# A change to a kernel

A Trainium2 kernel in raw Bass. Each change is traced through the code before it is run; then its result is given, and at the end why.

## The inputs

From the reference program:

~~~python
kernel_name = 'mk_adaln_attn_ffn_d1_seqx_r4_1d57a6'
~~~

The reference program's inputs, by name, type and shape:

~~~text
x: float32 [32, 64, 1024]
cond_128: float32 [32, 128]
fside_S_0: float32 [64]
L0_cond_W0: float32 [128, 128]
L0_cond_b0: float32 [128]
L0_cond_W1: float32 [128, 128]
L0_cond_b1: float32 [128]
L0_cond_W2: float32 [128, 8]
L0_cond_b2: float32 [8]
L0_cond_weight: float32 [8, 64, 64, 1]
L0_cond_bias_k: float32 [8, 64]
L0_attn_Wqkv: float32 [1024, 1088]
L0_attn_Wo: float32 [1024, 1024]
L0_cond2_weight: float32 [64, 16, 9]
L0_cond2_c_weight: float32 [64, 128]
L0_ffn_weight: float32 [1024, 1024]
L0_ffn_lora_A: float32 [8, 1024, 16]
L0_ffn_lora_B: float32 [8, 16, 1024]
L0_ffn_gw1: float32 [32, 1024]
L0_ffn_gb1: float32 [32]
L0_ffn_ln_gamma: float32 [32]
L0_ffn_ln_beta: float32 [32]
L0_ffn_gw2: float32 [8, 32]
L0_ffn_gb2: float32 [8]
~~~

## The kernel

This version passes the check below. Parts that the changes do not touch are left out, as marked.

~~~python
from contextlib import ExitStack
import numpy as np
import concourse.bass as bass
from concourse import mybir
F32 = mybir.dt.float32
F32R = mybir.dt.float32r
ALU = mybir.AluOpType
ACT = mybir.ActivationFunctionType
AX = mybir.AxisListType
P = 128
BS, CH, L = 32, 64, 1024
PAIRS = BS // 2
KC = L // P
NH, HD = 32, 32
QKV = NH * HD + 2 * HD
EX = 8
R = 16
GH = 4 * EX
LG = EX * R + GH
TAPS, PH = 9, 8
LP = L // PH
GROUPS = 4
GC = CH // GROUPS
Y_CUT = 416
N_TOK = BS * CH
CAPACITY = int(3.0 * N_TOK / EX)
HALF = 1024
NEG = -1e30
N_COND = 10
COND_ATT = 4
COND_ROWS = 8
COND_AGG = 5
GATE_VAR = 7
GATE_GAP = 24
GATE_STEPS = 29
def wait_past(eng, semaphore, value):
    if not isinstance(value, int) or value > 0:
        eng.wait_ge(semaphore, value)
def build(nc, xt, xp, emb_t, c_w0, c_b0, c_w1, c_b1, c_w2, c_b2, c_w, c_bk, wq, wkv, wo, tab, ident_d,
          conv_w, cw_t, fside, ffn_w, lg_w, lora_b, gate_c, out):
    agg_d = nc.dram_tensor("agg_d", (BS, CH, CH), F32, kind="Internal").ap()
    aggb_d = nc.dram_tensor("aggb_d", (PAIRS, P), F32, kind="Internal").ap()
    ctxb_d = nc.dram_tensor("ctxb_d", (PAIRS, P), F32, kind="Internal").ap()
    x1_d = nc.dram_tensor("x1_d", (PAIRS, P, L), F32, kind="Internal").ap()
    ctx = ExitStack()
    with ctx:
        def sb(name, shape, dt=F32, stack=ctx):
            return stack.enter_context(nc.sbuf_tensor(name, shape, dt))
        def sem(name):
            return ctx.enter_context(nc.semaphore(name))
        weights = ExitStack()
        wq_hi = sb("wq_hi", [P, KC, QKV], F32R, weights)
        wq_lo = sb("wq_lo", [P, KC, QKV], F32R, weights)
        weights.close()
        wd_hi = sb("wd_hi", [P, KC, L], F32R)
        wd_lo = sb("wd_lo", [P, KC, L], F32R)
        wc = sb("wc", [P, GROUPS, 2, P])
        assert 2 * QKV == 2 * L + P
        stage = sb("stage", [P, L])
        x8 = sb("x8", [P, 2 * GROUPS, LP + 1])
        ident = sb("ident", [P, P])
        a_mem = ExitStack()
        early = ExitStack()
        cw_sb = sb("cw_sb", [EX, CH * CH], F32, early)
        agg_sb = sb("agg_sb", [BS, CH * CH], F32, early)
        early.close()
        wo_hi = sb("wo_hi", [P, KC, L], F32R, a_mem)
        wo_lo = sb("wo_lo", [P, KC, L], F32R, a_mem)
        late = ExitStack()
        spare = sb("spare", [P, L], F32, late)
        late.close()
        x_hi = sb("x_hi", [P, KC, P], F32R, a_mem)
        x_lo = sb("x_lo", [P, KC, P], F32R, a_mem)
        tab_sb = sb("tab_sb", [P, NH, CH], F32, a_mem)
        sc = sb("sc", [P, NH, CH], F32, a_mem)
        pt = sb("pt", [P, NH // 2, P], F32, a_mem)
        qt = sb("qt", [P, KC, P], F32, a_mem)
        xt_sb = sb("xt_sb", [P, KC, P], F32, a_mem)
        y = sb("y", [P, L], F32, a_mem)
        bdk = sb("bdk", [P, 2, 4, CH], F32, a_mem)
# ... lines 81 to 100 left out
        att_s = sb("att_s", [BS, 3], F32, a_mem)
        att_t = sb("att_t", [EX, BS], F32, a_mem)
        rows = sb("rows", [BS, 2, CH], F32, a_mem)
        early = ExitStack()
        wsum = sb("wsum", [P, QKV], F32, early)
        wsumk4 = sb("wsumk4", [P, 4, HD], F32, early)
        emb_sb = sb("emb_sb", [P, BS], F32, early)
        cwt_sb = sb("cwt_sb", [P, CH], F32, early)
        wkv_sb = sb("wkv_sb", [P, KC, 2 * HD], F32, early)
        w0_sb = sb("w0_sb", [P, P], F32, early)
        w1_sb = sb("w1_sb", [P, P], F32, early)
        early.close()
        at_hi = sb("at_hi", [P, KC, P], F32R, a_mem)
        at_lo = sb("at_lo", [P, KC, P], F32R, a_mem)
        xres = sb("xres", [P, L], F32, a_mem)
        a_mem.close()
        acc = sb("acc", [P, PAIRS, L])
        x1r = sb("x1r", [P, L])
        ctxb = sb("ctxb", [P, P])
        cv = sb("cv", [P, 2, KC, P])
        cv_hi = sb("cv_hi", [P, 2, KC, P], F32R)
        cv_lo = sb("cv_lo", [P, 2, KC, P], F32R)
        lgw = sb("lgw", [P, KC, LG])
# ... lines 124 to 136 left out
        cnt = sb("cnt", [P, 2, EX])
        allow = sb("allow", [P, 2, EX])
        wmix = sb("wmix", [P, PAIRS, EX])
        ones_c = sb("ones_c", [P, P])
        tmpw = sb("tmpw", [P, 2, EX * R])
        tt_sb = sb("tt_sb", [P, 2, P])
        rows3 = "p a b -> p (a b)"
        places = [stage[:], x8[:].rearrange(rows3)[:, 0:L], sc[:, 0:16, :].rearrange(rows3), sc[:, 16:32, :].rearrange(rows3),
                  pt[:, 0:8, :].rearrange(rows3), pt[:, 8:16, :].rearrange(rows3), xres[:],
                  xt_sb[:].rearrange(rows3), y[:], spare[:]]
        PLACE = [0, 1, 2, 3, 4, 5, 0, 1] + [6, 0, 1, 6, 0, 1, 6, 0] + [0, 7, 9, 8, 0, 7, 9, 8]
        def before_in_place(n):
            return max((m for m in range(n) if PLACE[m] == PLACE[n]), default=None)
        def landed(eng, n):
            eng.wait_ge(ld_stage[PLACE[n]], 16 * (PLACE[:n + 1].count(PLACE[n])))
        slot = [ctx.enter_context(nc.psum_tensor(f"slot{i}", [P, HALF], F32)) for i in range(3)]
        bank6 = ctx.enter_context(nc.psum_tensor("bank6", [P, 512], F32))
        bank7 = ctx.enter_context(nc.psum_tensor("bank7", [P, 512], F32))
        ld_cond, ld_const, ld_late = sem("ld_cond"), sem("ld_const"), sem("ld_late")
        ld_wkv = sem("ld_wkv")
        ld_stage = [sem(f"ld_stage{k}") for k in range(len(places))]
        ld_xt, ld_agg, ld_aggb, ld_xres = sem("ld_xt"), sem("ld_agg"), sem("ld_aggb"), sem("ld_xres")
        st_rows, st_x1 = sem("st_rows"), sem("st_x1")
        zeroed, cond_pe, cond_act, cond_dve = sem("zeroed"), sem("cond_pe"), sem("cond_act"), sem("cond_dve")
        agg_act, agg_dve = sem("agg_act"), sem("agg_dve")
        w_hi_done, w_lo_done, w_sum_done = sem("w_hi_done"), sem("w_lo_done"), sem("w_sum_done")
        wsum_kv, cs_psum, cs_ready = sem("wsum_kv"), sem("cs_psum"), sem("cs_ready")
        wkv_hi_done, wkv_lo_done, kv_ready = sem("wkv_hi_done"), sem("wkv_lo_done"), sem("kv_ready")
        x_hi_ready, x_lo_ready, y_psum, y_ready = sem("x_hi_ready"), sem("x_lo_ready"), sem("y_psum"), sem("y_ready")
        qt_psum, qt_ready, vv_psum = sem("qt_psum"), sem("qt_ready"), sem("vv_psum")
        aggb_picked, bdv_ready = sem("aggb_picked"), sem("bdv_ready")
        score_psum, score_ready, max_ready = sem("score_psum"), sem("score_ready"), sem("max_ready")
        shifted, exp_ready, sum_ready = sem("shifted"), sem("exp_ready"), sem("sum_ready")
        rsum_ready, prob_ready, pt_psum, pt_ready = sem("rsum_ready"), sem("prob_ready"), sem("pt_psum"), sem("pt_ready")
        at_psum, at_hi_ready, at_lo_ready = sem("at_psum"), sem("at_hi_ready"), sem("at_lo_ready")
        wo_psum, x1_ready = sem("wo_psum"), sem("x1_ready")
        ld_b, ld_x8, ld_ctx, ld_x1r, st_out = sem("ld_b"), sem("ld_x8"), sem("ld_ctx"), sem("ld_x1r"), sem("st_out")
        pads_zero, conv_psum, cv_ready = sem("pads_zero"), sem("conv_psum"), sem("cv_ready")
        cv_hi_ready, cv_lo_ready, lg_psum, lg_ready = sem("cv_hi_ready"), sem("cv_lo_ready"), sem("lg_psum"), sem("lg_ready")
        main_psum, acc_ready = sem("main_psum"), sem("acc_ready")
        gate_dve, gate_act, cnt_hot, cnt_psum, wmix_ready = sem("gate_dve"), sem("gate_act"), sem("cnt_hot"), sem("cnt_psum"), sem("wmix_ready")
        routed = sem("routed")
        tmpw_ready, tt_psum, tt_ready, lb_psum, out_ready = sem("tmpw_ready"), sem("tt_psum"), sem("tt_ready"), sem("lb_psum"), sem("out_ready")
        LAST = PAIRS - 1
        flat = "p a b -> p (a b)"
        block = ctx.enter_context(nc.Block())
        @block.sync
        def _(sp):
            sp.dma_start(xt_sb[:], xt[0]).then_inc(ld_xt, 16)
            conds = ((emb_sb[:], emb_t), (w0_sb[:], c_w0), (b01_sb[:, 0:1], c_b0), (w1_sb[:], c_w1),
                     (b01_sb[:, 1:2], c_b1), (w2_sb[:], c_w2), (b2_sb[:], c_b2), (bk_sb[:], c_bk),
                     (cwt_sb[:], cw_t), (fs_sb[:], fside))
            assert len(conds) == N_COND
            for t, s in conds:
                sp.dma_start(t, s).then_inc(ld_cond, 16)
            sp.dma_start(wkv_sb[:], wkv).then_inc(ld_wkv, 16)
            sp.dma_start(ident[:], ident_d).then_inc(ld_const, 16)
            sp.dma_start(cw_sb[:], c_w).then_inc(ld_const, 16)
            def stage_in(n, src):
                m = before_in_place(n)
                if m is not None:
                    sp.wait_ge(w_hi_done, m + 1)
                    sp.wait_ge(w_lo_done, m + 1)
                    if m < KC:
                        sp.wait_ge(w_sum_done, m + 1)
                sp.dma_start(places[PLACE[n]], src).then_inc(ld_stage[PLACE[n]], 16)
            for c in range(KC):
                stage_in(c, wq[c])
            sp.wait_ge(agg_act, 2)
            sp.wait_ge(agg_dve, 2)
            sp.dma_start(agg_d.rearrange("b i o -> b (i o)"), agg_sb[:]).then_inc(st_rows, 16)
            sp.wait_ge(cond_dve, COND_ROWS)
            sp.dma_start(aggb_d.rearrange("n (b o) -> (n b) o", b=2), rows[:, 0, :]).then_inc(st_rows, 16)
            sp.dma_start(ctxb_d.rearrange("n (b o) -> (n b) o", b=2), rows[:, 1, :]).then_inc(st_rows, 16)
            sp.wait_ge(st_rows, 48)
            sp.wait_ge(zeroed, 4)
            def load_agg(n):
                for b in range(2):
                    for r in range(2):
                        sp.dma_start(bdagg[CH * b:CH * b + CH, b, r, :], agg_d[2 * n + b]).then_inc(ld_agg, 16)
                sp.dma_start(aggb[:], aggb_d[n].partition_broadcast(P)).then_inc(ld_aggb, 16)
            load_agg(0)
            for c in range(3):
                stage_in(KC + c, wo[c])
            sp.dma_start(tab_sb[:], tab).then_inc(ld_late, 16)
            def next_x(n):
                sp.wait_ge(y_psum, n)
                sp.dma_start(xt_sb[:], xt[n]).then_inc(ld_xt, 16)
            def next_agg(n):
                sp.wait_ge(vv_psum, n)
                sp.wait_ge(qt_ready, n)
                load_agg(n)
            def residual(n):
                wait_past(sp, st_x1, 16 * n)
                sp.dma_start(xres[:], xp[n]).then_inc(ld_xres, 16)
            def store_x1(n):
                sp.wait_ge(x1_ready, n + 1)
                sp.dma_start(x1_d[n], xres[:]).then_inc(st_x1, 16)
            next_x(1)
            next_agg(1)
            for c in range(3, KC):
                stage_in(KC + c, wo[c])
            next_x(2)
            sp.wait_ge(w_hi_done, 2 * KC)
            sp.wait_ge(w_lo_done, 2 * KC)
            def a_loads(i):
                next_agg(i + 1)
                residual(i - 1)
                next_x(i + 2)
                store_x1(i - 1)
            a_loads(1)
            with sp.Fori(2, LAST - 1) as i:
                a_loads(i)
            next_agg(LAST)
            residual(LAST - 2)
            for c in range(4):
                if c == 1:
                    sp.wait_ge(y_psum, PAIRS)
                if c == 3:
                    sp.wait_ge(qt_psum, PAIRS)
                stage_in(2 * KC + c, ffn_w[c])
            store_x1(LAST - 2)
            residual(LAST - 1)
            def load_x8(n):
                for qi in range(PH):
                    ph, first = (qi + PH // 2) % PH, int(qi < PH // 2)
                    sp.dma_start(x8[GC * qi:GC * qi + GC, :, first:first + LP],
                                 x1_d[n][:, LP * ph:LP * ph + LP].rearrange("(g c) l -> c g l", c=GC)
                                 ).then_inc(ld_x8, 16)
            def load_ctx(n):
                sp.dma_start(ctxb[:], ctxb_d[n].partition_broadcast(P)).then_inc(ld_ctx, 16)
# ... lines 268 to 286 left out
            def b_next(n):
                sp.wait_ge(conv_psum, n)
                load_x8(n)
                sp.wait_ge(cv_ready, n)
                load_ctx(n)
            def b_residual(n):
                sp.wait_ge(acc_ready, n)
                sp.dma_start(x1r[:], x1_d[n]).then_inc(ld_x1r, 16)
# ... lines 295 to 303 left out
        def _(pe):
            def split_product(dst, a_hi, a_lo, b_hi, b_lo, before=lambda c: None):
                for c in range(KC):
                    before(c)
                    for t, (a, b) in enumerate(((a_hi, b_hi), (a_hi, b_lo), (a_lo, b_hi))):
                        at = 0
                        for d in dst:
                            m = pe.matmul(d, a(c), b[:, c, at:at + d.shape[1]],
                                          start=(c == 0 and t == 0), stop=(c == KC - 1 and t == 2))
                            at += d.shape[1]
                return m
            def banks(s):
                return [slot[s][:, 0:512], slot[s][:, 512:1024]]
            pe.wait_ge(ld_cond, 16 * N_COND)
            pe.matmul(bank7[:, 0:BS], w0_sb[:], emb_sb[:], start=True, stop=True).then_inc(cond_pe, 1)
            pe.wait_ge(cond_act, 1)
            pe.matmul(bank7[:, BS:2 * BS], w1_sb[:], h_sb[:, 0, :], start=True, stop=True).then_inc(cond_pe, 1)
            pe.wait_ge(cond_act, 2)
            pe.matmul(bank7[0:BS, 64:64 + EX], h_sb[:, 1, :], w2_sb[:], start=True, stop=True).then_inc(cond_pe, 1)
            pe.wait_ge(cond_dve, COND_ATT)
            pe.wait_ge(ld_const, 32)
            pe.transpose(bank7[0:EX, 128:128 + BS], att[:], ident[0:BS, 0:BS]).then_inc(cond_pe, 1)
            pe.wait_ge(cond_dve, COND_ATT + 1)
            pe.wait_ge(zeroed, 4)
            pe.matmul(bank7[0:BS, 192:192 + CH], att_t[:], bk_sb[:, 0, :], start=True, stop=True)
            pe.matmul(bank7[:, 256:256 + BS], bk_sb[:, :, :].rearrange(flat), att_t[:], start=True, stop=True)
            pe.matmul(bank7[0:BS, 320:320 + CH], ones[0:1, 0:BS], fs_sb[:], start=True, stop=False)
            pe.matmul(bank7[0:BS, 320:320 + CH], emb_sb[:], cwt_sb[:], start=False, stop=True).then_inc(cond_pe, 1)
            for g in range(4):
                if g == 3:
                    pe.wait_ge(agg_act, 1)
                for k in range(2):
                    at = HALF * g + 512 * k
                    m = pe.matmul(slot[g % 3][0:BS, 512 * k:512 * k + 512], att_t[:], cw_sb[:, at:at + 512],
                                  start=True, stop=True)
                m.then_inc(cond_pe, 1)
            def products(n, before=lambda c: None):
                pe.wait_ge(x_hi_ready, n + 1)
                pe.wait_ge(x_lo_ready, n + 1)
                split_product([slot[2][:, 0:Y_CUT], slot[2][:, 512:512 + Y_CUT], bank6[:, 0:QKV - 2 * Y_CUT]],
                              lambda c: x_hi[:, c, :], lambda c: x_lo[:, c, :], wq_hi, wq_lo, before
                              ).then_inc(y_psum, 1)
            def mix_q(n):
                pe.wait_ge(y_ready, n + 1)
                pe.wait_ge(ld_agg, 64 * (n + 1))
                for c in range(KC):
                    if c == 2 * Y_CUT // P:
                        pe.wait_ge(kv_ready, n + 1)
                    pe.matmul(slot[2][:, P * c:P * c + P].rearrange("p (b o) -> p b o", b=2),
                              y[:, P * c:P * c + P], bdagg[:, :, 0, :], start=True, stop=True)
                pe.matmul(bank6[:, 2 * P:3 * P].rearrange("p (b o) -> p b o", b=2), yk4[:, :, :].rearrange(flat),
                          bdagg[:, :, 0, :], start=True, stop=True).then_inc(qt_psum, 1)
            def mix_v(n):
                for b in range(2):
                    m = pe.matmul(bank7[:, HD * b:HD * b + HD], bdagg[:, b, :, :].rearrange(flat), yv[:],
                                  start=True, stop=True)
                m.then_inc(vv_psum, 1)
            def scores(i):
                pe.wait_ge(qt_ready, i + 1)
                for hh in range(2):
                    for c in range(4):
                        for b in range(2):
                            m = pe.matmul(slot[hh][CH * b:CH * b + CH, 256 * c:256 * c + 256],
                                          qt[:, 4 * hh + c, CH * b:CH * b + CH],
                                          bdk[:, b, :, :].rearrange(flat), start=True, stop=True)
                    m.then_inc(score_psum, 1)
            def turn_probs(i):
                for hh in range(2):
                    pe.wait_ge(prob_ready, 2 * i + hh + 1)
                    for k in range(8):
                        h = 16 * hh + 2 * k
                        m = pe.transpose(slot[hh][:, P * k:P * k + P], sc[:, h:h + 2, :].rearrange(flat), ident[:])
                    m.then_inc(pt_psum, 1)
            def attend(i):
                pe.wait_ge(pt_ready, 2 * i + 2)
                pe.wait_ge(bdv_ready, i + 1)
                for b in range(2):
                    for eo in range(2):
                        m = pe.matmul(slot[2][CH * eo:CH * eo + CH, 512 * b:512 * b + 512]
                                      .rearrange("p (c t) -> p c t", c=KC), bdv[:, b, :],
                                      pt[:, eo::2, CH * b:CH * b + CH], start=True, stop=True)
                m.then_inc(at_psum, 1)
            def project(n):
                pe.wait_ge(at_hi_ready, n + 1)
                pe.wait_ge(at_lo_ready, n + 1)
                split_product(banks(1), lambda c: at_hi[:, c, :], lambda c: at_lo[:, c, :], wo_hi, wo_lo
                              ).then_inc(wo_psum, 1)
            def chunk_split(c):
                pe.wait_ge(w_hi_done, c + 1)
                pe.wait_ge(w_lo_done, c + 1)
            pe.wait_ge(agg_act, 2)
            pe.wait_ge(wkv_hi_done, 1)
            pe.wait_ge(wkv_lo_done, 1)
            products(0, chunk_split)
            pe.wait_ge(wsum_kv, 2)
            pe.wait_ge(w_sum_done, KC)
            pe.wait_ge(cond_dve, COND_ROWS)
            for c in range(KC):
                pe.matmul(bank7[:, 128 + c:129 + c], wsum[:, P * c:P * c + P], ones[:, 0:1], start=True, stop=True)
            pe.matmul(bank7[:, 136:137], wsumk4[:, :, :].rearrange(flat), ones[:, 0:1], start=True, stop=True)
            pe.matmul(bank7[:, 160:160 + HD], ones[:], wsum[:, L + HD:QKV], start=True, stop=True
                      ).then_inc(cs_psum, 1)
            mix_q(0)
            pe.wait_ge(cs_ready, 2)
            mix_v(0)
            def pair(i, first=False):
                wait_past(pe, x1_ready, i - 1)
                scores(i)
                wait_past(pe, at_lo_ready, i)
                products(i + 1)
                turn_probs(i)
                mix_q(i + 1)
                if not first:
                    pe.wait_ge(pt_ready, 2 * i + 2)
                    project(i - 1)
                pe.wait_ge(qt_ready, i + 2)
                attend(i)
                mix_v(i + 1)
            pe.wait_ge(agg_dve, 2)
            pair(0, True)
            chunk_split(2 * KC - 1)
            pair(1)
            with pe.Fori(2, LAST) as i:
                pair(i)
            pe.wait_ge(x1_ready, LAST - 1)
            scores(LAST)
            pe.wait_ge(score_ready, 2 * PAIRS)
            project(LAST - 1)
            pe.wait_ge(x1_ready, LAST)
            turn_probs(LAST)
            pe.wait_ge(at_lo_ready, LAST)
            attend(LAST)
            def conv(n):
                pe.wait_ge(ld_x8, 16 * PH * (n + 1))
                for g in range(2 * GROUPS):
                    for s in range(2):
                        m = pe.matmul(slot[0][:, P * g:P * g + P], x8[:, g, s:s + LP], wc[:, g % GROUPS, s, :], start=(s == 0), stop=(s == 1))
                m.then_inc(conv_psum, 1)
            def gate_and_lora(n, u):
                pe.wait_ge(cv_ready, n + 1)
                wait_past(pe, lg_ready, n)
                for c in range(KC):
                    m = pe.matmul(bank6[:, 0:LG], cv[:, u, c, :], lgw[:, c, :], start=(c == 0), stop=(c == KC - 1))
                m.then_inc(lg_psum, 1)
            def dense(n, u):
                pe.wait_ge(cv_hi_ready, n + 1)
                pe.wait_ge(cv_lo_ready, n + 1)
                wait_past(pe, acc_ready, n)
                split_product(banks(1), lambda c: cv_hi[:, u, c, :], lambda c: cv_lo[:, u, c, :], wd_hi, wd_lo
                              ).then_inc(main_psum, 1)
# ... lines 454 to 458 left out
            def two_pairs(i):
                for u in range(2):
                    pe.wait_ge(cv_ready, 2 * i + u + 1)
                    conv(2 * i + u + 1)
                    gate_and_lora(2 * i + u, u)
                    dense(2 * i + u, u)
# ... lines 465 to 475 left out
            pe.wait_ge(lg_ready, PAIRS)
            pe.matmul(bank6[:, 256:256 + 2 * EX], ones_c[:], cnt[:, :, :].rearrange(flat), start=True, stop=True
                      ).then_inc(cnt_psum, 1)
            turned = [bank6, bank7]
            def lora(i, first=False):
                for u in range(2):
                    pe.wait_ge(tmpw_ready, 2 * i + u + 1)
                    pe.transpose(turned[u][:, 0:P], tmpw[:, u, :], ident[:]).then_inc(tt_psum, 1)
                for u in range(2):
                    n = 2 * i + u
                    pe.wait_ge(tt_ready, n + 1)
                    if not first:
                        pe.wait_ge(out_ready, n - 1)
                    for k in range(2):
                        m = pe.matmul(slot[u][:, 512 * k:512 * k + 512], tt_sb[:, u, :],
                                      lb_sb[:, 512 * k:512 * k + 512], start=True, stop=True)
                    m.then_inc(lb_psum, 1)
            pe.wait_ge(acc_ready, PAIRS)
            pe.wait_ge(ld_b, 48)
            lora(0, True)
            with pe.Fori(1, PAIRS // 2) as i:
                lora(i)
        @block.scalar
        def _(act):
            act.wait_ge(ld_xt, 16)
            act.activation(x_hi[:], xt_sb[:], ACT.Copy).then_inc(x_hi_ready, 1)
            act.wait_ge(ld_cond, 16 * N_COND)
            for t in range(2):
                act.wait_ge(cond_pe, t + 1)
                act.activation(h_sb[:, t, :], bank7[:, BS * t:BS * t + BS], ACT.Gelu, bias=b01_sb[:, t:t + 1]
                               ).then_inc(cond_act, 1)
            act.wait_ge(cond_dve, 2)
            act.activation(att[:], att[:], ACT.Exp, bias=att_s[:, 0:1], accum_out=att_s[:, 1:2]).then_inc(cond_act, 1)
            def split_hi(n, dst, c):
                landed(act, n)
                act.activation(dst[:, c, 0:L], places[PLACE[n]], ACT.Copy).then_inc(w_hi_done, 1)
            def x_high(n):
                act.wait_ge(ld_xt, 16 * (n + 1))
                act.activation(x_hi[:], xt_sb[:], ACT.Copy).then_inc(x_hi_ready, 1)
            def y_copy(n):
                act.wait_ge(y_psum, n + 1)
                act.activation(y[:, 0:2 * Y_CUT].rearrange("p (k n) -> p k n", k=2),
                               slot[2][:].rearrange("p (k n) -> p k n", k=2)[:, :, 0:Y_CUT], ACT.Copy
                               ).then_inc(y_ready, 1)
                k_at = L - 2 * Y_CUT
                act.activation(y[:, 2 * Y_CUT:L], bank6[:, 0:k_at], ACT.Copy)
                act.activation(yk4[:], bank6[:, k_at:k_at + HD].unsqueeze(1).to_broadcast([P, 4, HD]), ACT.Copy)
                act.activation(yv[:], bank6[:, k_at + HD:k_at + 2 * HD], ACT.Copy).then_inc(kv_ready, 1)
            def exps(i):
                for hh in range(2):
                    act.wait_ge(shifted, 2 * i + hh + 1)
                    half = sc[:, 16 * hh:16 * hh + 16, :]
                    act.activation(half, half, ACT.Exp).then_inc(exp_ready, 1)
            def pt_copy(i):
                for hh in range(2):
                    act.wait_ge(pt_psum, 2 * i + hh + 1)
                    act.activation(pt[:, 8 * hh:8 * hh + 8, :], slot[hh][:].rearrange("p (h t) -> p h t", h=8),
                                   ACT.Copy).then_inc(pt_ready, 1)
            def at_high(i):
                act.wait_ge(at_psum, i + 1)
                act.activation(at_hi[:, :, :].rearrange("p c (b t) -> p b c t", b=2),
                               slot[2][:].rearrange("p (b c t) -> p b c t", b=2, c=KC), ACT.Copy
                               ).then_inc(at_hi_ready, 1)
            act.wait_ge(ld_wkv, 16)
            act.activation(wq_hi[:, :, L:QKV], wkv_sb[:], ACT.Copy).then_inc(wkv_hi_done, 1)
            for c in range(2):
                split_hi(c, wq_hi, c)
            for g in (0, 2):
                act.wait_ge(cond_pe, COND_AGG + g + 1)
                act.activation(agg_sb[:, HALF * g:HALF * g + HALF], slot[g % 3][0:BS, :], ACT.Copy
                               ).then_inc(agg_act, 1)
            for c in range(2, KC):
                split_hi(c, wq_hi, c)
            y_copy(0)
            x_high(1)
            exps(0)
            act.wait_ge(st_rows, 48)
            for c in range(KC):
                split_hi(KC + c, wo_hi, c)
            y_copy(1)
            pt_copy(0)
            x_high(2)
            at_high(0)
            def pair(i):
                exps(i)
                y_copy(i + 1)
                pt_copy(i)
                x_high(i + 2)
                at_high(i)
            with act.Fori(1, LAST - 1) as i:
                pair(i)
            exps(LAST - 1)
            y_copy(LAST)
            pt_copy(LAST - 1)
            for c in range(4):
                split_hi(2 * KC + c, wd_hi, c)
            at_high(LAST - 1)
            exps(LAST)
            for c in range(4, KC):
                split_hi(2 * KC + c, wd_hi, c)
            pt_copy(LAST)
            at_high(LAST)
            def conv_high(n, u):
                act.wait_ge(cv_ready, n + 1)
                act.activation(cv_hi[:, u, :, :], cv[:, u, :, :], ACT.Copy).then_inc(cv_hi_ready, 1)
            def lg_copy(n):
                act.wait_ge(lg_psum, n + 1)
                wait_past(act, gate_dve, GATE_STEPS * n)
                act.activation(tmp_a[:, bass.ds(n, 1), :], bank6[:, 0:EX * R].unsqueeze(1), ACT.Copy)
                act.activation(g_in[:], bank6[:, EX * R:LG], ACT.Copy).then_inc(lg_ready, 1)
            def gate_parts(n):
                act.wait_ge(gate_dve, GATE_STEPS * n + GATE_VAR)
                act.activation(g_s[:, 2:3], g_s[:, 1:2], ACT.Sqrt).then_inc(gate_act, 1)
                act.wait_ge(gate_dve, GATE_STEPS * n + GATE_GAP)
                act.activation(g_s[:, 5:6], g_s[:, 4:5], ACT.Exp).then_inc(gate_act, 1)
            conv_high(0, 0)
            def two_pairs(i):
                for u in range(2):
                    lg_copy(2 * i + u)
                    wait_past(act, main_psum, 2 * i + u)
                    conv_high(2 * i + u + 1, 1 - u)
                    gate_parts(2 * i + u)
# ... lines 598 to 607 left out
            def turned_copy(i):
                for u in range(2):
                    act.wait_ge(tt_psum, 2 * i + u + 1)
                    wait_past(act, lb_psum, 2 * i)
                    act.activation(tt_sb[:, u, :], turned[u][:, 0:P], ACT.Copy).then_inc(tt_ready, 1)
            turned_copy(0)
            with act.Fori(1, PAIRS // 2) as i:
                turned_copy(i)
        @block.gpsimd
        def _(pool):
            for t, v in ((bdagg, 0.0), (bdk, 0.0), (bdv, 0.0), (ones, 1.0)):
                pool.memset(t[:], v).then_inc(zeroed, 1)
            def x_low(n):
                pool.wait_ge(x_hi_ready, n + 1)
                pool.tensor_tensor(x_lo[:], xt_sb[:], x_hi[:].bitcast(F32), ALU.subtract).then_inc(x_lo_ready, 1)
            x_low(0)
            for c in range(1, KC):
                landed(pool, c)
                if c == 1:
                    landed(pool, 0)
                    before = places[PLACE[0]]
                else:
                    pool.wait_ge(w_sum_done, c)
                    before = wsum[:, 0:L]
                pool.tensor_tensor(wsum[:, 0:L], before, places[PLACE[c]], ALU.add
                                   ).then_inc(w_sum_done, 2 if c == 1 else 1)
            pool.wait_ge(y_psum, 1)
            x_low(1)
            def shift_and_norm(i):
                for t, (ready, op, done) in enumerate(((max_ready, ALU.subtract, shifted), (rsum_ready, ALU.mult, prob_ready))):
                    v = (mx, rs)[t]
                    for hh in range(2):
                        pool.wait_ge(ready, 2 * i + hh + 1)
                        half = sc[:, 16 * hh:16 * hh + 16, :]
                        pool.tensor_tensor(half, half, v[:, 16 * hh:16 * hh + 16].unsqueeze(2)
                                           .to_broadcast([P, 16, CH]), op).then_inc(done, 1)
            with pool.Fori(0, LAST - 1) as i:
                shift_and_norm(i)
                x_low(i + 2)
            shift_and_norm(LAST - 1)
            shift_and_norm(LAST)
            def conv_low(n, u):
                pool.wait_ge(cv_hi_ready, n + 1)
                pool.tensor_tensor(cv_lo[:, u, :, :], cv[:, u, :, :], cv_hi[:, u, :, :].bitcast(F32), ALU.subtract
                                   ).then_inc(cv_lo_ready, 1)
            with pool.Fori(0, PAIRS // 2) as i:
                for u in range(2):
                    conv_low(2 * i + u, u)
            pool.wait_ge(wmix_ready, 1)
            pool.wait_ge(lg_ready, PAIRS)
            def weigh(n, u):
                pool.tensor_tensor(tmpw[:, u, :].rearrange("p (a e r) -> p a e r", a=1, r=R),
                                   tmp_a[:, bass.ds(n, 1), :].rearrange("p a (e r) -> p a e r", r=R),
                                   wmix[:, bass.ds(n, 1), :].unsqueeze(3).to_broadcast([P, 1, EX, R]), ALU.mult
                                   ).then_inc(tmpw_ready, 1)
            weigh(0, 0)
            weigh(1, 1)
            with pool.Fori(1, PAIRS // 2) as i:
                for u in range(2):
                    pool.wait_ge(tt_psum, 2 * i + u - 1)
                    weigh(2 * i + u, u)
        @block.vector
        def _(dve):
            def cond(ins, value):
                ins.then_inc(cond_dve, 1)
                dve.wait_ge(cond_dve, value)
            dve.wait_ge(cond_pe, 3)
            dve.wait_ge(ld_cond, 16 * N_COND)
            cond(dve.tensor_tensor(att[:], bank7[0:BS, 64:64 + EX], b2_sb[:], ALU.add), 1)
            cond(dve.tensor_reduce(att_s[:, 0:1], att[:], AX.X, ALU.max, negate=True), 2)
            dve.wait_ge(cond_act, 3)
            cond(dve.reciprocal(att_s[:, 2:3], att_s[:, 1:2]), 3)
            cond(dve.tensor_scalar(att[:], att[:], att_s[:, 2:3], None, ALU.mult), COND_ATT)
            dve.wait_ge(cond_pe, 4)
            cond(dve.tensor_copy(att_t[:], bank7[0:EX, 128:128 + BS]), COND_ATT + 1)
            dve.wait_ge(cond_pe, COND_AGG)
            dve.tensor_copy(rows[:, 0, :], bank7[0:BS, 192:192 + CH]).then_inc(cond_dve, 1)
            dve.tensor_copy(rows[:, 1, :], bank7[0:BS, 320:320 + CH]).then_inc(cond_dve, 1)
            dve.tensor_copy(aggb_c[:], bank7[:, 256:256 + BS]).then_inc(cond_dve, 1)
            def split_lo(n, dst_hi, dst_lo, c):
                dve.wait_ge(w_hi_done, n + 1)
                dve.tensor_tensor(dst_lo[:, c, 0:L], places[PLACE[n]], dst_hi[:, c, 0:L].bitcast(F32), ALU.subtract
                                  ).then_inc(w_lo_done, 1)
            dve.wait_ge(wkv_hi_done, 1)
            dve.tensor_tensor(wq_lo[:, :, L:QKV], wkv_sb[:], wq_hi[:, :, L:QKV].bitcast(F32), ALU.subtract
                              ).then_inc(wkv_lo_done, 1)
            split_lo(0, wq_hi, wq_lo, 0)
            split_lo(1, wq_hi, wq_lo, 1)
            for g in (1, 3):
                dve.wait_ge(cond_pe, COND_AGG + g + 1)
                dve.tensor_copy(agg_sb[:, HALF * g:HALF * g + HALF], slot[g % 3][0:BS, :]).then_inc(agg_dve, 1)
            for c in range(2, KC):
                split_lo(c, wq_hi, wq_lo, c)
            dve.tensor_reduce(wsum[:, L:QKV], wkv_sb[:].rearrange("p c n -> p n c"), AX.X, ALU.add).then_inc(wsum_kv, 1)
            dve.wait_ge(wsum_kv, 1)
            dve.tensor_copy(wsumk4[:], wsum[:, L:L + HD].unsqueeze(1).to_broadcast([P, 4, HD])).then_inc(wsum_kv, 1)
            dve.wait_ge(cs_psum, 1)
            dve.tensor_copy(cs_q[:], bank7[:, 128:128 + KC + 1]).then_inc(cs_ready, 1)
            dve.tensor_copy(cs_v[:], bank7[:, 160:160 + HD]).then_inc(cs_ready, 1)
            dve.wait_ge(cs_ready, 2)
            def mixed_q(n):
                dve.wait_ge(qt_psum, n + 1)
                dve.wait_ge(ld_aggb, 16 * (n + 1))
                for c in range(KC):
                    dve.scalar_tensor_tensor(out=qt[:, c, :], in0=aggb[:], scalar=cs_q[:, c:c + 1],
                                             in1=slot[2][:, P * c:P * c + P], op0=ALU.mult, op1=ALU.add)
                for j in range(4):
                    q = slice(32 * j, 32 * j + 32)
                    last = dve.scalar_tensor_tensor(
                        out=bdk[q, :, j, :], in0=aggb[q, :].rearrange("p (b k) -> p b k", b=2),
                        scalar=cs_q[q, KC:KC + 1], in1=bank6[q, 2 * P:3 * P].rearrange("p (b k) -> p b k", b=2),
                        op0=ALU.mult, op1=ALU.add)
                last.then_inc(qt_ready, 1)
            def mixed_v(n):
                dve.wait_ge(vv_psum, n + 1)
                dve.tensor_copy(aggb_p[:], aggb_c[:, bass.ds(2 * n, 2)]).then_inc(aggb_picked, 1)
                dve.wait_ge(aggb_picked, n + 1)
                for b in range(2):
                    for r in range(2):
                        q = slice(CH * r, CH * r + CH)
                        last = dve.scalar_tensor_tensor(
                            out=bdv[q, b, HD * r:HD * r + HD], in0=cs_v[q, :], scalar=aggb_p[q, b:b + 1],
                            in1=bank7[q, HD * b:HD * b + HD], op0=ALU.mult, op1=ALU.add)
                last.then_inc(bdv_ready, 1)
# ... lines 732 to 735 left out
            mixed_v(0)
            def softmax_parts(i):
                for hh in range(2):
                    half = sc[:, 16 * hh:16 * hh + 16, :]
                    dve.wait_ge(score_psum, 2 * i + hh + 1)
                    dve.scalar_tensor_tensor(out=half, in0=slot[hh][:].rearrange("p (h k) -> p h k", h=16),
                                             scalar=HD ** -0.5, in1=tab_sb[:, 16 * hh:16 * hh + 16, :],
                                             op0=ALU.mult, op1=ALU.add).then_inc(score_ready, 1)
                    dve.wait_ge(score_ready, 2 * i + hh + 1)
                    dve.tensor_reduce(mx[:, 16 * hh:16 * hh + 16], half, AX.X, ALU.max).then_inc(max_ready, 1)
                for hh in range(2):
                    half = sc[:, 16 * hh:16 * hh + 16, :]
                    dve.wait_ge(exp_ready, 2 * i + hh + 1)
                    dve.tensor_reduce(sm[:, 16 * hh:16 * hh + 16], half, AX.X, ALU.add).then_inc(sum_ready, 1)
                    dve.wait_ge(sum_ready, 2 * i + hh + 1)
                    dve.reciprocal(rs[:, 16 * hh:16 * hh + 16], sm[:, 16 * hh:16 * hh + 16]).then_inc(rsum_ready, 1)
            def residual(n):
                dve.wait_ge(wo_psum, n + 1)
                dve.wait_ge(ld_xres, 16 * (n + 1))
                dve.tensor_tensor(xres[:], slot[1][:], xres[:], ALU.add).then_inc(x1_ready, 1)
            def at_low(i):
                dve.wait_ge(at_hi_ready, i + 1)
                split = "p c (b t) -> p b c t"
                dve.tensor_tensor(at_lo[:, :, :].rearrange(split, b=2),
                                  slot[2][:].rearrange("p (b c t) -> p b c t", b=2, c=KC),
                                  at_hi[:, :, :].bitcast(F32).rearrange(split, b=2), ALU.subtract
                                  ).then_inc(at_lo_ready, 1)
            softmax_parts(0)
            for c in range(KC):
                split_lo(KC + c, wo_hi, wo_lo, c)
            mixed_q(1)
            at_low(0)
            mixed_v(1)
            with dve.Fori(1, LAST - 1) as i:
                softmax_parts(i)
                mixed_q(i + 1)
                residual(i - 1)
                at_low(i)
                mixed_v(i + 1)
            softmax_parts(LAST - 1)
            mixed_q(LAST)
            dve.memset(x8[0:CH, :, 0:1], 0.0)
            dve.memset(x8[CH:P, :, LP:LP + 1], 0.0).then_inc(pads_zero, 1)
            for c in range(4):
                split_lo(2 * KC + c, wd_hi, wd_lo, c)
            residual(LAST - 2)
            at_low(LAST - 1)
            mixed_v(LAST)
            softmax_parts(LAST)
            for c in range(4, KC):
                split_lo(2 * KC + c, wd_hi, wd_lo, c)
            residual(LAST - 1)
            at_low(LAST)
            def conv_sum(n, u):
                dve.wait_ge(conv_psum, n + 1)
                dve.wait_ge(ld_ctx, 16 * (n + 1))
                dve.tensor_tensor(cv[:, u, :, :].rearrange("p c (g t) -> p c g t", t=GC),
                                  slot[0][:].rearrange("p (g c t) -> p c g t", c=PH, t=GC),
                                  ctxb[:].rearrange("p (c g t) -> p c g t", c=1, t=GC)
                                  .to_broadcast([P, KC, 2 * GROUPS, GC]), ALU.add).then_inc(cv_ready, 1)
            def dense_sum(n):
                dve.wait_ge(main_psum, n + 1)
                dve.wait_ge(ld_x1r, 16 * (n + 1))
                dve.tensor_tensor(acc[:, bass.ds(n, 1), :], slot[1][:].unsqueeze(1), x1r[:].unsqueeze(1), ALU.add
                                  ).then_inc(acc_ready, 1)
# ... lines 801 to 807 left out
                def step(ins):
                    steps[0] += 1
                    ins.then_inc(gate_dve, 1)
                    dve.wait_ge(gate_dve, GATE_STEPS * n + steps[0])
# ... lines 812 to 882 left out
def _phased(a):
    return a.reshape(*a.shape[:-1], LP, PH).swapaxes(-1, -2).reshape(a.shape)
def _layout(i):
# ... lines 886 to 896 left out
    a["c_b2"] = np.tile(i["L0_cond_b2"], (BS, 1))
# ... lines 898 to 920 left out
    def in_rows(m):
        return m.reshape(LP, PH, -1)
# ... lines 923 to 926 left out
    a["gate_c"] = np.tile(np.concatenate([i["L0_ffn_gb1"], i["L0_ffn_ln_gamma"], i["L0_ffn_ln_beta"],
# ... lines 928 to 930 left out
def kernel(**inputs):
# ... lines 932 to 936 left out
    for name, a in host.items():
        arrays[f"in_{name}"] = a
        args[name] = nc.dram_tensor(f"in_{name}", a.shape, mybir.dt.from_np(a.dtype), kind="ExternalInput").ap()
    out = nc.dram_tensor("out_0", (PAIRS, P, L), F32, kind="ExternalOutput").ap()
# ... lines 941 to 944 left out
~~~

## The check

Each version is built for the chip and then run in the instruction-level simulator with its race detector on. The run must end, and the outputs must be finite and agree with the reference within bounds. A version can fail by a data race, a semaphore race, a deadlock, NaN or inf, wrong values, a read of memory that it has not written, or a refusal by the build. The simulator fills memory that was never written with NaN and refuses most reads of bytes that still belong to an earlier tile.

## Change 1, to the kernel above

~~~diff
--- before.py
+++ after.py
@@ -62,7 +62,7 @@
         a_mem = ExitStack()
         early = ExitStack()
         cw_sb = sb("cw_sb", [EX, CH * CH], F32, early)
-        agg_sb = sb("agg_sb", [BS, CH * CH], F32, early)
+        agg_sb = sb("agg_sb", [P, L], F32, early)
         early.close()
         wo_hi = sb("wo_hi", [P, KC, L], F32R, a_mem)
         wo_lo = sb("wo_lo", [P, KC, L], F32R, a_mem)
@@ -111,6 +111,9 @@
         w1_sb = sb("w1_sb", [P, P], F32, early)
         early.close()
         at_hi = sb("at_hi", [P, KC, P], F32R, a_mem)
+        early = ExitStack()
+        spare2 = sb("spare2", [P, L], F32, early)
+        early.close()
         at_lo = sb("at_lo", [P, KC, P], F32R, a_mem)
         xres = sb("xres", [P, L], F32, a_mem)
         a_mem.close()
@@ -143,8 +146,8 @@
         rows3 = "p a b -> p (a b)"
         places = [stage[:], x8[:].rearrange(rows3)[:, 0:L], sc[:, 0:16, :].rearrange(rows3), sc[:, 16:32, :].rearrange(rows3),
                   pt[:, 0:8, :].rearrange(rows3), pt[:, 8:16, :].rearrange(rows3), xres[:],
-                  xt_sb[:].rearrange(rows3), y[:], spare[:]]
-        PLACE = [0, 1, 2, 3, 4, 5, 0, 1] + [6, 0, 1, 6, 0, 1, 6, 0] + [0, 7, 9, 8, 0, 7, 9, 8]
+                  xt_sb[:].rearrange(rows3), y[:], spare[:], spare2[:]]
+        PLACE = [0, 1, 2, 3, 4, 5, 0, 1] + [6, 0, 1, 10, 6, 0, 1, 10] + [0, 7, 9, 8, 0, 7, 9, 8]
         def before_in_place(n):
             return max((m for m in range(n) if PLACE[m] == PLACE[n]), default=None)
         def landed(eng, n):
@@ -158,7 +161,7 @@
         ld_xt, ld_agg, ld_aggb, ld_xres = sem("ld_xt"), sem("ld_agg"), sem("ld_aggb"), sem("ld_xres")
         st_rows, st_x1 = sem("st_rows"), sem("st_x1")
         zeroed, cond_pe, cond_act, cond_dve = sem("zeroed"), sem("cond_pe"), sem("cond_act"), sem("cond_dve")
-        agg_act, agg_dve = sem("agg_act"), sem("agg_dve")
+        agg_copied = sem("agg_copied")
         w_hi_done, w_lo_done, w_sum_done = sem("w_hi_done"), sem("w_lo_done"), sem("w_sum_done")
         wsum_kv, cs_psum, cs_ready = sem("wsum_kv"), sem("cs_psum"), sem("cs_ready")
         wkv_hi_done, wkv_lo_done, kv_ready = sem("wkv_hi_done"), sem("wkv_lo_done"), sem("kv_ready")
@@ -182,13 +185,13 @@
         block = ctx.enter_context(nc.Block())
         @block.sync
         def _(sp):
-            sp.dma_start(xt_sb[:], xt[0]).then_inc(ld_xt, 16)
             conds = ((emb_sb[:], emb_t), (w0_sb[:], c_w0), (b01_sb[:, 0:1], c_b0), (w1_sb[:], c_w1),
                      (b01_sb[:, 1:2], c_b1), (w2_sb[:], c_w2), (b2_sb[:], c_b2), (bk_sb[:], c_bk),
                      (cwt_sb[:], cw_t), (fs_sb[:], fside))
             assert len(conds) == N_COND
             for t, s in conds:
                 sp.dma_start(t, s).then_inc(ld_cond, 16)
+            sp.dma_start(xt_sb[:], xt[0]).then_inc(ld_xt, 16)
             sp.dma_start(wkv_sb[:], wkv).then_inc(ld_wkv, 16)
             sp.dma_start(ident[:], ident_d).then_inc(ld_const, 16)
             sp.dma_start(cw_sb[:], c_w).then_inc(ld_const, 16)
@@ -202,13 +205,14 @@
                 sp.dma_start(places[PLACE[n]], src).then_inc(ld_stage[PLACE[n]], 16)
             for c in range(KC):
                 stage_in(c, wq[c])
-            sp.wait_ge(agg_act, 2)
-            sp.wait_ge(agg_dve, 2)
-            sp.dma_start(agg_d.rearrange("b i o -> b (i o)"), agg_sb[:]).then_inc(st_rows, 16)
+            sp.wait_ge(agg_copied, 1)
+            for g in range(4):
+                sp.dma_start(agg_d[:, GC * g:GC * g + GC, :].rearrange("b i o -> b (i o)"),
+                             agg_sb[BS * g:BS * g + BS, :]).then_inc(st_rows, 16)
             sp.wait_ge(cond_dve, COND_ROWS)
             sp.dma_start(aggb_d.rearrange("n (b o) -> (n b) o", b=2), rows[:, 0, :]).then_inc(st_rows, 16)
             sp.dma_start(ctxb_d.rearrange("n (b o) -> (n b) o", b=2), rows[:, 1, :]).then_inc(st_rows, 16)
-            sp.wait_ge(st_rows, 48)
+            sp.wait_ge(st_rows, 96)
             sp.wait_ge(zeroed, 4)
             def load_agg(n):
                 for b in range(2):
@@ -233,18 +237,23 @@
                 sp.wait_ge(x1_ready, n + 1)
                 sp.dma_start(x1_d[n], xres[:]).then_inc(st_x1, 16)
             next_x(1)
+            sp.wait_ge(cs_psum, 1)
+            stage_in(KC + 3, wo[3])
             next_agg(1)
-            for c in range(3, KC):
+            for c in range(4, KC):
                 stage_in(KC + c, wo[c])
             next_x(2)
+            next_agg(2)
             sp.wait_ge(w_hi_done, 2 * KC)
             sp.wait_ge(w_lo_done, 2 * KC)
+            residual(0)
+            next_x(3)
+            store_x1(0)
             def a_loads(i):
                 next_agg(i + 1)
                 residual(i - 1)
                 next_x(i + 2)
                 store_x1(i - 1)
-            a_loads(1)
             with sp.Fori(2, LAST - 1) as i:
                 a_loads(i)
             next_agg(LAST)
@@ -329,14 +338,12 @@
             pe.matmul(bank7[:, 256:256 + BS], bk_sb[:, :, :].rearrange(flat), att_t[:], start=True, stop=True)
             pe.matmul(bank7[0:BS, 320:320 + CH], ones[0:1, 0:BS], fs_sb[:], start=True, stop=False)
             pe.matmul(bank7[0:BS, 320:320 + CH], emb_sb[:], cwt_sb[:], start=False, stop=True).then_inc(cond_pe, 1)
-            for g in range(4):
-                if g == 3:
-                    pe.wait_ge(agg_act, 1)
-                for k in range(2):
+            for k in range(2):
+                for g in range(4):
                     at = HALF * g + 512 * k
-                    m = pe.matmul(slot[g % 3][0:BS, 512 * k:512 * k + 512], att_t[:], cw_sb[:, at:at + 512],
-                                  start=True, stop=True)
-                m.then_inc(cond_pe, 1)
+                    m = pe.matmul(slot[0][BS * g:BS * g + BS, 512 * k:512 * k + 512], att_t[:],
+                                  cw_sb[:, at:at + 512], start=True, stop=True)
+            m.then_inc(cond_pe, 1)
             def products(n, before=lambda c: None):
                 pe.wait_ge(x_hi_ready, n + 1)
                 pe.wait_ge(x_lo_ready, n + 1)
@@ -391,7 +398,6 @@
             def chunk_split(c):
                 pe.wait_ge(w_hi_done, c + 1)
                 pe.wait_ge(w_lo_done, c + 1)
-            pe.wait_ge(agg_act, 2)
             pe.wait_ge(wkv_hi_done, 1)
             pe.wait_ge(wkv_lo_done, 1)
             products(0, chunk_split)
@@ -406,22 +412,23 @@
             mix_q(0)
             pe.wait_ge(cs_ready, 2)
             mix_v(0)
-            def pair(i, first=False):
+            def pair(i):
                 wait_past(pe, x1_ready, i - 1)
                 scores(i)
                 wait_past(pe, at_lo_ready, i)
                 products(i + 1)
                 turn_probs(i)
                 mix_q(i + 1)
-                if not first:
+                if not isinstance(i, int) or i > 0:
                     pe.wait_ge(pt_ready, 2 * i + 2)
+                    if isinstance(i, int):
+                        chunk_split(2 * KC - 1)
                     project(i - 1)
                 pe.wait_ge(qt_ready, i + 2)
                 attend(i)
                 mix_v(i + 1)
-            pe.wait_ge(agg_dve, 2)
-            pair(0, True)
-            chunk_split(2 * KC - 1)
+            pe.wait_ge(agg_copied, 1)
+            pair(0)
             pair(1)
             with pe.Fori(2, LAST) as i:
                 pair(i)
@@ -497,8 +504,6 @@
                 lora(i)
         @block.scalar
         def _(act):
-            act.wait_ge(ld_xt, 16)
-            act.activation(x_hi[:], xt_sb[:], ACT.Copy).then_inc(x_hi_ready, 1)
             act.wait_ge(ld_cond, 16 * N_COND)
             for t in range(2):
                 act.wait_ge(cond_pe, t + 1)
@@ -538,31 +543,34 @@
                                ).then_inc(at_hi_ready, 1)
             act.wait_ge(ld_wkv, 16)
             act.activation(wq_hi[:, :, L:QKV], wkv_sb[:], ACT.Copy).then_inc(wkv_hi_done, 1)
-            for c in range(2):
-                split_hi(c, wq_hi, c)
-            for g in (0, 2):
-                act.wait_ge(cond_pe, COND_AGG + g + 1)
-                act.activation(agg_sb[:, HALF * g:HALF * g + HALF], slot[g % 3][0:BS, :], ACT.Copy
-                               ).then_inc(agg_act, 1)
+            x_high(0)
+            split_hi(0, wq_hi, 0)
+            split_hi(1, wq_hi, 1)
+            act.wait_ge(cond_pe, COND_AGG + 1)
+            act.activation(agg_sb[:], slot[0][:], ACT.Copy).then_inc(agg_copied, 1)
             for c in range(2, KC):
                 split_hi(c, wq_hi, c)
             y_copy(0)
+            act.wait_ge(st_rows, 96)
             x_high(1)
+            for c in range(4):
+                split_hi(KC + c, wo_hi, c)
             exps(0)
-            act.wait_ge(st_rows, 48)
-            for c in range(KC):
-                split_hi(KC + c, wo_hi, c)
             y_copy(1)
             pt_copy(0)
             x_high(2)
             at_high(0)
             def pair(i):
                 exps(i)
+                if isinstance(i, int):
+                    for c in range(4, KC):
+                        split_hi(KC + c, wo_hi, c)
                 y_copy(i + 1)
                 pt_copy(i)
                 x_high(i + 2)
                 at_high(i)
-            with act.Fori(1, LAST - 1) as i:
+            pair(1)
+            with act.Fori(2, LAST - 1) as i:
                 pair(i)
             exps(LAST - 1)
             y_copy(LAST)
@@ -693,9 +701,6 @@
                               ).then_inc(wkv_lo_done, 1)
             split_lo(0, wq_hi, wq_lo, 0)
             split_lo(1, wq_hi, wq_lo, 1)
-            for g in (1, 3):
-                dve.wait_ge(cond_pe, COND_AGG + g + 1)
-                dve.tensor_copy(agg_sb[:, HALF * g:HALF * g + HALF], slot[g % 3][0:BS, :]).then_inc(agg_dve, 1)
             for c in range(2, KC):
                 split_lo(c, wq_hi, wq_lo, c)
             dve.tensor_reduce(wsum[:, L:QKV], wkv_sb[:].rearrange("p c n -> p n c"), AX.X, ALU.add).then_inc(wsum_kv, 1)
@@ -761,12 +766,19 @@
                                   at_hi[:, :, :].bitcast(F32).rearrange(split, b=2), ALU.subtract
                                   ).then_inc(at_lo_ready, 1)
             softmax_parts(0)
-            for c in range(KC):
+            for c in range(4):
                 split_lo(KC + c, wo_hi, wo_lo, c)
             mixed_q(1)
             at_low(0)
             mixed_v(1)
-            with dve.Fori(1, LAST - 1) as i:
+            softmax_parts(1)
+            for c in range(4, KC):
+                split_lo(KC + c, wo_hi, wo_lo, c)
+            mixed_q(2)
+            residual(0)
+            at_low(1)
+            mixed_v(2)
+            with dve.Fori(2, LAST - 1) as i:
                 softmax_parts(i)
                 mixed_q(i + 1)
                 residual(i - 1)
~~~

### Trace

1. The diff in order.
 - `agg_sb` goes from [32, 4096] to [128, 1024], in the region below `wo_hi`.
 - `spare2` [P, L] is opened after `at_hi` and closed before `at_lo`.
 - `places` gains index 10. Entries 8..15 of `PLACE` become 6, 0, 1, 10, 6, 0, 1, 10.
 - `agg_act` and `agg_dve` become `agg_copied`.
 - The first `xt_sb` load moves behind the cond loads.
 - The agg store becomes four DMAs, and `st_rows` targets go to 96.
 - SP: load 11 waits for `cs_psum`, loads 12..15 follow `next_agg(1)`, and `a_loads(1)` is unrolled.
 - PE: the agg matmuls all go to `slot[0]` at four partition offsets. `chunk_split(15)` moves into `pair(1)`.
 - ACT and DVE: the wo splits are cut into chunks 0..3 and 4..7, and pair 1 is peeled.

2. Agg matmuls. Each writes `slot[0][BS * g:BS * g + BS, 512 * k:...]`, which is 32 rows at 0, 32, 64, 96, one 512-column bank each. Does `start=True` for g=1 damage g=0 in the same bank? The Trainium skill's PSUM page states that the clear covers bits, not data, on the written quadrants of that bank, and here each group is a single matmul in its own quadrant. K is 8 at row 0 for all, so there are no different row tiles. `cond_pe` reaches 5 at the `cwt_sb` matmul after the fs matmul and 6 after the last agg matmul; ACT waits `COND_AGG + 1` = 6. Closed.

3. Agg copy and store. Row block g, column j of `slot[0]` is flat element 1024g + j of the 4096. With CH = 64, that is i = 16g + j // 64, and `agg_d[:, GC * g:GC * g + GC, :]` is i from 16g to 16g+15. It matches. `st_rows`: 4·16 + 2·16 = 96. SP `load_agg` waits 96, and ACT waits 96 before any wo split. `cw_sb` (16 KiB) and `agg_sb` (4 KiB) lie in the first 20 KiB of `wo_hi`; the matmul reads end before the ACT copy and the stores end before the wait passes. Closed.

4. Removed waits. `pe.wait_ge(agg_act, 2)` protected `slot[2]` when it carried agg data; now only `slot[0]` does, and `products(0)` writes `slot[2]` and `bank6`. The first later write of `slot[0]` is `scores(0)`, behind `pe.wait_ge(agg_copied, 1)`. Closed.

5. `x_high(0)` waits `ld_xt` 16 and gives `x_hi_ready` 1, which `x_low(0)` on Pool and `products(0)` await. The count is unchanged. `x_high(1)` follows `y_copy(0)`, so `y_psum` 1 has passed and the `x_hi` reads are done.

6. First use of `spare2`, bytes from the base of `at_hi`. The earlier small tensors are `wsum` 0..4352, `wsumk4` to 4864, `emb_sb` to 4992, `cwt_sb` to 5248, `wkv_sb` to 7296, `w0_sb` to 7808, `w1_sb` to 8320. `at_hi` is 0..4096, and `spare2` is 4096..8192. Does load 11 overwrite something still read? SP has `sp.wait_ge(cs_psum, 1)` before it. PE raises that after the column sums, having waited `wsum_kv` 2, `wkv_hi_done` and `wkv_lo_done`; PE's own reads of `w0_sb`, `w1_sb`, `emb_sb` and `cwt_sb` come earlier. All readers are covered for the first load.

7. After `early.close()` comes `at_lo = sb("at_lo", [P, KC, P], F32R, a_mem)`: 8·128·4 = 4096 bytes at 4096..8192. So `at_lo` and `spare2` are the same bytes exactly. Place 10 is used twice: n = 11 and n = 15. When does `at_lo` come into use relative to each?

8. n = 11: DVE runs `softmax_parts(0)`, `split_lo` for 8..11, `mixed_q(1)`, then `at_low(0)`. `split_lo(11)` waits `w_hi_done` 12, so ACT's read is over, and its own read precedes `mixed_q(1)`, whose `qt_ready` 2 PE awaits before `attend(0)`; `at_psum` 1 and then `at_hi_ready` 1, which `at_low(0)` awaits, carry that on. The first load is consumed before `at_low(0)` writes.

9. n = 15: `before_in_place(15)` is 11, so SP waits `w_hi_done` 12 and `w_lo_done` 12, then issues wo[7] into `spare2`. Its other waits since load 11 are `next_agg(1)` (`vv_psum` 1, `qt_ready` 1) and those of loads 12..14, for chunks 8..10. None concerns `at_lo_ready` or `wo_psum`.
 DVE, after `split_lo(11)`, proceeds to `mixed_q(1)` and `at_low(0)`, which writes `at_lo` after `at_hi_ready` 1. Is that write held until load 15 has been consumed? The readers are ACT `split_hi(15)`, inside `pair(1)` after `exps(1)`, and DVE `split_lo(15)`, after `softmax_parts(1)`. Both follow `at_low(0)`: ACT's `at_high(0)` stands before `pair(1)`, and DVE's own order is `at_low(0)`, `mixed_v(1)`, `softmax_parts(1)`, `split_lo(12..15)`.

10. Is there any chain from the DMA's completion to `at_low(0)`, or the reverse? Completion is `ld_stage[10]` = 32, awaited only by `landed(act, 15)`, after `at_high(0)` in ACT's order. In reverse, SP issues load 15 without awaiting anything after `w_lo_done` 12. The DMA write and the DVE write into 4096..8192 are therefore unordered.
 The values are also spoiled either way: if the DMA lands first, `at_low(0)` overwrites wo[7] before the splits; if it lands later, the low part of pair 0 is gone before `project(0)`, which is behind `chunk_split(15)` in `pair(1)`. So both contents must coexist in one 4 KiB area.

11. Deadlock on the new order? `split_hi(8..11)` need loads 8..11. Load 11 needs `cs_psum`, which PE gives after `products(0)` and DVE's `wsum_kv`, neither needing the wo splits. `exps(0)` then follows with `shifted`. `project(0)` waits for `pt_ready` 4; ACT's `pt_copy(1)` comes after `split_hi(12..15)` and `y_copy(2)`, and `y_psum` 3 comes from `products(2)` earlier in `pair(1)`. SP's `next_x(3)` needs `y_psum` 3 as well. No cycle found.

12. `residual(0)` loads `xres` after `w_hi_done` and `w_lo_done` 16, so place 6 (loads 8 and 12) is already drained. `store_x1(0)` follows `x1_ready` 1, and DVE's peeled `residual(0)` supplies it after `wo_psum` 1. Closed.

13. Weighing. The unordered pair is the DMA of wo[7] into `spare2` against `at_low(0)` into `at_lo`, present on every schedule because no wait joins them. Wrong values would follow, but the race detector should meet the conflicting writes first. The forecast is a data race.

Verdict before the run: it fails with a data race (chance of passing: 3 in 100).

### Result

The version read memory that it had not written, or went out of bounds.

~~~text
RuntimeError: Attempt to read data for sbuf tensor spare2 (id: 59) accessed memory that's potentially conflicting with
  - at_lo (line 48, 
~~~

## Trying a fix

Steps 7, 9 and 10 found it: the message's `spare2` is place 10, and `at_lo` holds the same bytes when load 15 is read. The message is cut after "line 48, ". A repair needs another place for load 15; `xres`, place 6, is free until `residual(0)`, provided the load is issued after `next_x(2)`.

~~~diff
--- before.py
+++ after.py
@@ -148,5 +148,5 @@
                   pt[:, 0:8, :].rearrange(rows3), pt[:, 8:16, :].rearrange(rows3), xres[:],
                   xt_sb[:].rearrange(rows3), y[:], spare[:], spare2[:]]
-        PLACE = [0, 1, 2, 3, 4, 5, 0, 1] + [6, 0, 1, 10, 6, 0, 1, 10] + [0, 7, 9, 8, 0, 7, 9, 8]
+        PLACE = [0, 1, 2, 3, 4, 5, 0, 1] + [6, 0, 1, 10, 6, 0, 1, 6] + [0, 7, 9, 8, 0, 7, 9, 8]
         def before_in_place(n):
             return max((m for m in range(n) if PLACE[m] == PLACE[n]), default=None)
@@ -241,8 +241,9 @@
             stage_in(KC + 3, wo[3])
             next_agg(1)
-            for c in range(4, KC):
+            for c in range(4, KC - 1):
                 stage_in(KC + c, wo[c])
             next_x(2)
             next_agg(2)
+            stage_in(2 * KC - 1, wo[KC - 1])
             sp.wait_ge(w_hi_done, 2 * KC)
             sp.wait_ge(w_lo_done, 2 * KC)
~~~

`spare2` now serves load 11 alone, and its splits end before `at_low(0)`. Load 15 waits for `w_hi_done` and `w_lo_done` 13, given inside pair 1. The new risk is a deadlock: `x_high(2)` precedes those splits, so `next_x(2)` must be issued first, which the moved line ensures. `next_agg(2)` needs only `mix_v(1)` and `mixed_q(1)`. `residual(0)` still waits for 16 splits. Left-out lines and a second hidden fault remain the main doubt. Chance of passing: 88 in 100.

The patched version passed the check.

The run confirms that load 15 in `xres` passes; the patched version was not run on a chip. The patch cures the fault: `spare2` serves load 11 alone. It gives up load 15's early issue, which now follows `next_agg(2)` and the splits of chunk 12 in pair 1. Moving the `stage_in` line was not tested alone. Bytes of its own for `spare2` would also do, if the left-out tensors leave 4 KiB.

## Why change 1 failed

The rule is the stated check: most reads of bytes that now belong to another tile are refused. Load 15 is read only by `split_hi(15)` and `split_lo(15)`, both after `at_low(0)`; the refused read is likely ACT's, since DVE's waits for `w_hi_done` 16. Before the change load 15 went to place 0, `stage`, which shares no bytes with a later tile.

By the code a chip would be harmed (not run): once load 15 has landed, `at_low(0)` overwrites `wo[7]` before it is split, so chunk 7 of `wo_hi` and `wo_lo` is wrong.

The trace in hindsight. Steps 7 to 9 reached the cause; step 10 drew the wrong ordering from it. It asked for a chain from the DMA to `at_low(0)` and found only `landed(act, 15)`.

It overlooked ACT's order `pt_copy(0)`, `x_high(2)`, `at_high(0)`. `x_high(2)` waits for `ld_xt` 48, raised by `next_x(2)`, which SP issued after load 15 in the failing version. So load 15 was issued before `at_low(0)` could start. The Trainium skill's DMA page says that a semaphore increment lands after every earlier write from its SDMA engine. If both transfers use all 16 engines, as 128-partition tiles suggest, load 15 has landed too. Under that condition the order is fixed: load, overwrite, late read.

Step 13 repeated that no wait joins the two, and ranked a race over the read that step 9 had placed after `at_low(0)`. Step 9's reason for ACT was too weak: `at_high(0)` standing before `pair(1)` does not put `at_low(0)` before `split_hi(15)`. The link is `exps(1)`, which waits for `shifted` 3; Pool gives that after `max_ready` 3, which DVE raises in `softmax_parts(1)`, after `at_low(0)`. The stated check refuses such a read by name. The second branch in step 10, a load landing later, is thus unlikely.

The same wait decides the patched version: load 15 now awaits the splits of chunk 12, which stand behind `x_high(2)` on ACT, so it has to be issued after `next_x(2)`.

To carry over. When a staging buffer shares bytes with a later tile, check each load of the place: no write of that tile may fall between the load and its last reader, and the load may not land while the tile's contents are still to be read. Before calling the pair unordered, follow each other wait on the way, including waits on DMAs issued later on the same queue.
